# Retiming the PE and ScalarE work slots inside the scan turn: xn transposes, input projection, GLU value half and shared-expert gate projection

A Trainium2 kernel in raw Bass, reviewed for correctness before it was run.

## The reference

~~~python
import numpy as np
import jax
import jax.numpy as jnp
def _softmax(x, axis=-1):
    return jax.nn.softmax(x, axis=axis)
def _gelu(x):
    return jax.nn.gelu(x, approximate=True)
def _silu(x):
    return jax.nn.silu(x)
def _sigmoid(x):
    return jax.nn.sigmoid(x)
def _layernorm(x, axis=-1, eps=1e-05):
    m = jnp.mean(x, axis=axis, keepdims=True)
    v = jnp.var(x, axis=axis, keepdims=True)
    return (x - m) / jnp.sqrt(v + eps)
def _scatter_add(tgt, idx, src, axis=0):
    return tgt.at[idx].add(src)
def _segment_sum(src, seg, n):
    return jax.ops.segment_sum(src, seg, n)
kernel_name = 'mk_seq_preln_d1_jaxref_r4_4eb185'
def setup_inputs(seed: int=0):
    np.random.seed(seed)
    _w = jnp.asarray
    def _L0_attn_setup():
        import jax, jax.numpy as jnp
        import numpy as np
        D_MODEL = 256
        D_STATE = 16
        D_CONV = 4
        EXPAND = 2
        D_INNER = EXPAND * D_MODEL
        DT_RANK = D_MODEL // 16
        B_, L_ = (2, 256)
        def _selective_scan(u, dt, A, Bm, Cm, D):
            dA = jnp.exp(dt[..., None] * A)
            dBu = (dt * u)[..., None] * Bm[:, :, None, :]
            def step(h, inp):
                dA_t, dBu_t = inp
                h = dA_t * h + dBu_t
                return (h, h)
            h0 = jnp.zeros((u.shape[0], u.shape[2], A.shape[1]), u.dtype)
            _, hs = jax.lax.scan(step, h0, (dA.swapaxes(0, 1), dBu.swapaxes(0, 1)))
            y = jnp.einsum('lbdn,bln->bld', hs, Cm)
            return y + u * D
        key = jax.random.key(seed)
        ks = jax.random.split(key, 8)
        s = 0.02
        A_log = jnp.log(jnp.tile(jnp.arange(1, D_STATE + 1, dtype=jnp.float32)[None, :], (D_INNER, 1)))
        return {'x': jax.random.normal(ks[0], (B_, L_, D_MODEL), jnp.float32), 'ln_g': jnp.ones((D_MODEL,), jnp.float32), 'ln_b': jnp.zeros((D_MODEL,), jnp.float32), 'in_proj_w': jax.random.normal(ks[1], (2 * D_INNER, D_MODEL), jnp.float32) * s, 'conv_w': jax.random.normal(ks[2], (D_INNER, 1, D_CONV), jnp.float32) * s, 'conv_b': jnp.zeros((D_INNER,), jnp.float32), 'x_proj_w': jax.random.normal(ks[3], (DT_RANK + 2 * D_STATE, D_INNER), jnp.float32) * s, 'dt_proj_w': jax.random.normal(ks[4], (D_INNER, DT_RANK), jnp.float32) * s, 'dt_proj_b': jnp.full((D_INNER,), -4.6, jnp.float32), 'A_log': A_log, 'D': jnp.ones((D_INNER,), jnp.float32), 'out_proj_w': jax.random.normal(ks[5], (D_MODEL, D_INNER), jnp.float32) * s, 'glu_w': jax.random.normal(ks[6], (2 * D_MODEL, D_MODEL), jnp.float32) * s, 'glu_b': jnp.zeros((2 * D_MODEL,), jnp.float32)}
    _L0_attn_in = _L0_attn_setup()
    def _L0_ffn_setup():
        import jax, jax.numpy as jnp
        import numpy as np
        TOP_K = 8
        CAPACITY = 128
        def _silu(x):
            return x * jax.nn.sigmoid(x)
        key = jax.random.key(seed)
        ks = jax.random.split(key, 7)
        B, S, H, E, I, Is = (2, 256, 256, 64, 128, 512)
        s = 0.05
        return {'hidden_states': jax.random.normal(ks[0], (B, S, H), jnp.float32), 'gate_w': jax.random.normal(ks[1], (H, E), jnp.float32) * s, 'shared_gate_w': jax.random.normal(ks[2], (H, 1), jnp.float32) * s, 'shared_gate_up_w': jax.random.normal(ks[3], (H, 2 * Is), jnp.float32) * s, 'shared_down_w': jax.random.normal(ks[4], (Is, H), jnp.float32) * s, 'expert_gate_up_w': jax.random.normal(ks[5], (E, H, 2 * I), jnp.float32) * s, 'expert_down_w': jax.random.normal(ks[6], (E, I, H), jnp.float32) * s}
    _L0_ffn_in = _L0_ffn_setup()
    _d = {'L0_attn_x': _L0_attn_in['x'], 'L0_attn_ln_g': _L0_attn_in['ln_g'], 'L0_attn_ln_b': _L0_attn_in['ln_b'], 'L0_attn_in_proj_w': _L0_attn_in['in_proj_w'], 'L0_attn_conv_w': _L0_attn_in['conv_w'], 'L0_attn_conv_b': _L0_attn_in['conv_b'], 'L0_attn_x_proj_w': _L0_attn_in['x_proj_w'], 'L0_attn_dt_proj_w': _L0_attn_in['dt_proj_w'], 'L0_attn_dt_proj_b': _L0_attn_in['dt_proj_b'], 'L0_attn_A_log': _L0_attn_in['A_log'], 'L0_attn_D': _L0_attn_in['D'], 'L0_attn_out_proj_w': _L0_attn_in['out_proj_w'], 'L0_attn_glu_w': _L0_attn_in['glu_w'], 'L0_attn_glu_b': _L0_attn_in['glu_b'], 'L0_ffn_gate_w': _L0_ffn_in['gate_w'], 'L0_ffn_shared_gate_w': _L0_ffn_in['shared_gate_w'], 'L0_ffn_shared_gate_up_w': _L0_ffn_in['shared_gate_up_w'], 'L0_ffn_shared_down_w': _L0_ffn_in['shared_down_w'], 'L0_ffn_expert_gate_up_w': _L0_ffn_in['expert_gate_up_w'], 'L0_ffn_expert_down_w': _L0_ffn_in['expert_down_w']}
    _x0 = _d['L0_attn_x']
    _d['L0_attn_x'] = jax.random.normal(jax.random.fold_in(jax.random.key(seed), 1), (32, 512, 256), dtype=_x0.dtype)
    del _x0
    return _d
def reference(L0_attn_x, L0_attn_ln_g, L0_attn_ln_b, L0_attn_in_proj_w, L0_attn_conv_w, L0_attn_conv_b, L0_attn_x_proj_w, L0_attn_dt_proj_w, L0_attn_dt_proj_b, L0_attn_A_log, L0_attn_D, L0_attn_out_proj_w, L0_attn_glu_w, L0_attn_glu_b, L0_ffn_gate_w, L0_ffn_shared_gate_w, L0_ffn_shared_gate_up_w, L0_ffn_shared_down_w, L0_ffn_expert_gate_up_w, L0_ffn_expert_down_w):
    def _L0_attn_ref(x, ln_g, ln_b, in_proj_w, conv_w, conv_b, x_proj_w, dt_proj_w, dt_proj_b, A_log, D, out_proj_w, glu_w, glu_b):
        import jax, jax.numpy as jnp
        import numpy as np
        D_MODEL = 256
        D_STATE = 16
        D_CONV = 4
        EXPAND = 2
        D_INNER = EXPAND * D_MODEL
        DT_RANK = D_MODEL // 16
        B_, L_ = (2, 256)
        def _selective_scan(u, dt, A, Bm, Cm, D):
            dA = jnp.exp(dt[..., None] * A)
            dBu = (dt * u)[..., None] * Bm[:, :, None, :]
            def step(h, inp):
                dA_t, dBu_t = inp
                h = dA_t * h + dBu_t
                return (h, h)
            h0 = jnp.zeros((u.shape[0], u.shape[2], A.shape[1]), u.dtype)
            _, hs = jax.lax.scan(step, h0, (dA.swapaxes(0, 1), dBu.swapaxes(0, 1)))
            y = jnp.einsum('lbdn,bln->bld', hs, Cm)
            return y + u * D
        skip = x
        mu = x.mean(-1, keepdims=True)
        var = x.var(-1, keepdims=True)
        xn = (x - mu) * jax.lax.rsqrt(var + 1e-05) * ln_g + ln_b
        xz = xn @ in_proj_w.T
        xp, z = (xz[..., :D_INNER], xz[..., D_INNER:])
        xc = jax.lax.conv_general_dilated(xp.transpose(0, 2, 1), conv_w, (1,), [(D_CONV - 1, 0)], dimension_numbers=('NCH', 'OIH', 'NCH'), feature_group_count=D_INNER)
        xc = jax.nn.silu((xc + conv_b[:, None]).transpose(0, 2, 1))
        x_dbl = xc @ x_proj_w.T
        dt = x_dbl[..., :DT_RANK]
        Bm = x_dbl[..., DT_RANK:DT_RANK + D_STATE]
        Cm = x_dbl[..., DT_RANK + D_STATE:]
        dt = jax.nn.softplus(dt @ dt_proj_w.T + dt_proj_b)
        A = -jnp.exp(A_log)
        y = _selective_scan(xc, dt, A, Bm, Cm, D)
        y = y * jax.nn.silu(z)
        m = y @ out_proj_w.T
        m = jax.nn.gelu(m, approximate=False)
        g = m @ glu_w.T + glu_b
        m = g[..., :D_MODEL] * jax.nn.sigmoid(g[..., D_MODEL:])
        return m + skip
    def _L0_ffn_ref(hidden_states, gate_w, shared_gate_w, shared_gate_up_w, shared_down_w, expert_gate_up_w, expert_down_w):
        import jax, jax.numpy as jnp
        import numpy as np
        TOP_K = 8
        CAPACITY = 128
        def _silu(x):
            return x * jax.nn.sigmoid(x)
        B, S, H = hidden_states.shape
        x = hidden_states.reshape(-1, H)
        T = x.shape[0]
        E = gate_w.shape[1]
        Is = shared_gate_up_w.shape[1] // 2
        I = expert_gate_up_w.shape[2] // 2
        gu = x @ shared_gate_up_w
        shared = _silu(gu[:, :Is]) * gu[:, Is:] @ shared_down_w
        shared = shared * jax.nn.sigmoid(x @ shared_gate_w)
        logits = x @ gate_w
        probs = jax.nn.softmax(logits.astype(jnp.float32), axis=-1)
        w, idx = jax.lax.top_k(probs, TOP_K)
        w = (w / jnp.sum(w, axis=-1, keepdims=True)).astype(x.dtype)
        e_flat = idx.reshape(-1)
        w_flat = w.reshape(-1)
        A = e_flat.shape[0]
        tok = jnp.arange(A) // TOP_K
        onehot = jax.nn.one_hot(e_flat, E, dtype=jnp.int32)
        pos = jnp.take_along_axis(jnp.cumsum(onehot, axis=0) - 1, e_flat[:, None], axis=1)[:, 0]
        slot = jnp.minimum(pos, CAPACITY)
        buf = jnp.zeros((E, CAPACITY + 1, H), x.dtype).at[e_flat, slot].set(x[tok])
        gu_e = jnp.einsum('ech,ehf->ecf', buf, expert_gate_up_w)
        act = _silu(gu_e[..., :I]) * gu_e[..., I:]
        out_e = jnp.einsum('eci,eih->ech', act, expert_down_w)
        y = out_e[e_flat, slot] * w_flat[:, None]
        y = jnp.where((pos < CAPACITY)[:, None], y, jnp.zeros_like(y))
        y = y.reshape(T, TOP_K, H).sum(axis=1)
        return (y + shared).reshape(B, S, H)
    x = L0_attn_x
    x = x + _L0_attn_ref(_layernorm(x, axis=-1), L0_attn_ln_g, L0_attn_ln_b, L0_attn_in_proj_w, L0_attn_conv_w, L0_attn_conv_b, L0_attn_x_proj_w, L0_attn_dt_proj_w, L0_attn_dt_proj_b, L0_attn_A_log, L0_attn_D, L0_attn_out_proj_w, L0_attn_glu_w, L0_attn_glu_b)
    x = x + _L0_ffn_ref(_layernorm(x, axis=-1), L0_ffn_gate_w, L0_ffn_shared_gate_w, L0_ffn_shared_gate_up_w, L0_ffn_shared_down_w, L0_ffn_expert_gate_up_w, L0_ffn_expert_down_w)
    return x
_drawn_inputs = setup_inputs
def setup_inputs(seed=0):
    import zlib
    import numpy as np
    out = dict(_drawn_inputs(seed))
    spreads = {'L0_attn_ln_g': (1.0, 0.6),
     'L0_attn_ln_b': (0.0, 0.8),
     'L0_attn_conv_b': (0.0, 0.8),
     'L0_attn_dt_proj_b': (-4.599999904632568, 0.6),
     'L0_attn_D': (1.0, 0.6),
     'L0_attn_glu_b': (0.0, 2.0)}
    factors = {'L0_attn_in_proj_w': 8.0,
     'L0_attn_conv_w': 8.0,
     'L0_attn_x_proj_w': 8.0,
     'L0_attn_dt_proj_w': 8.0,
     'L0_attn_A_log': 8.0,
     'L0_attn_out_proj_w': 8.0,
     'L0_attn_glu_w': 8.0,
     'L0_ffn_gate_w': 31.326,
     'L0_ffn_expert_gate_up_w': 28.235,
     'L0_ffn_expert_down_w': 28.307,
     'L0_ffn_shared_gate_w': 8.0,
     'L0_ffn_shared_gate_up_w': 8.0,
     'L0_ffn_shared_down_w': 8.0}
    for name, (base, spread) in spreads.items():
        noise = np.random.default_rng([zlib.crc32(name.encode()), seed]).standard_normal(out[name].shape)
        drawn = base * np.exp(spread * noise) if base else spread * noise
        out[name] = jnp.asarray(drawn.astype(out[name].dtype))
    for name, factor in factors.items():
        out[name] = (out[name] * factor).astype(out[name].dtype)
    return out
~~~

## The kernel before

This version passed the check below.

Parts that the change does not touch are left out, as marked.

~~~python
from contextlib import ExitStack
import concourse.bass as bass
from concourse import mybir
F32 = mybir.dt.float32
BF16 = mybir.dt.bfloat16
I32 = mybir.dt.int32
ACT = mybir.ActivationFunctionType
ALU = mybir.AluOpType
AX = mybir.AxisListType
P = 128
B, L, DM = 32, 512, 256
T = B * L
NT = L // P
FM = DM // P
DI = 2 * DM
J = DI // P
N = 16
R = 16
TAPS = 4
PAD = TAPS - 1
E, CAP, TOPK = 64, 128, 8
IS = 512
KS = IS // P
IE = 128
ROW = DM + E
TILES = T // P
EPS = 1e-5
HR = 4
PREP_T, PREP_X, PREP_Z, PREP_S, PREP_D, PREP_USES = 0, 2, 6, 10, 11, 15
(POST_M, POST_G, POST_V, POST_MT, POST_XT, POST_R, POST_SG,
 POST_SG2, POST_C, POST_SU, POST_SU2, POST_DN, POST_USES) = range(13)
def mamba_moe(nc, x, vectors, in_wT, conv_w, x_wT, dt_wT, a_log, out_wT, glu_wT, router_w, sgu_w, sdown_w, egu_w, edown_w, out, counts, table, ends):
    ctx = ExitStack()
    with ctx:
        def sb(name, shape, dt=F32):
            return ctx.enter_context(nc.sbuf_tensor(name, shape, dt))
        def sem(name):
            return ctx.enter_context(nc.semaphore(name))
# ... lines 39 to 96 left out
        ER = 4
        IR = 8
# ... lines 99 to 115 left out
        ps = ctx.enter_context(nc.psum_tensor("ps", [P, 8, L], F32))
# ... lines 117 to 399 left out
        def _(act):
# ... lines 401 to 485 left out
            def prep_at(p, h, at):
                for f in range(FM):
                    if at == T_AT[f]:
                        read_xnT(p, f)
                for j in range(J):
                    if at == X_AT[j]:
                        read_xp(p, j)
                    if at == Z_AT[j]:
# ... lines 494 to 504 left out
            def post_at(q, h, at):
# ... lines 506 to 511 left out
                if at == EXP_AT:
                    router_exp(q)
                if at == SG_AT[1]:
                    read_gates(q, 0)
                if at == C_AT:
                    read_counts(q, h)
                if at == SG_AT[3]:
                    read_gates(q, 1)
                if at == HID_AT:
# ... lines 521 to 577 left out
        def _(pe):
# ... lines 579 to 697 left out
            def prep_at(p, at):
                for f in range(FM):
                    if at == T_AT[f]:
                        turn_xn(p, f)
                for j in range(J):
                    if at == X_AT[j]:
                        project_in(p, PREP_X + j, j)
                    if at == Z_AT[j]:
# ... lines 706 to 711 left out
            def post_at(q, h, at):
# ... lines 713 to 715 left out
                for f in range(FM):
                    if at == G_AT[f]:
                        project_glu(q, POST_G, 1, f)
                    if at == V_AT[f]:
                        project_glu(q, POST_V, 0, f)
                if at == MT_AT:
# ... lines 722 to 728 left out
                for k in range(KS):
                    if at == SG_AT[k]:
                        shared_up(q, (POST_SG, POST_SG2)[k // 2], k, k % 2)
                    if at == SU_AT[k]:
# ... lines 733 to 854 left out
                normalise(ln1, 1, p, xn, xn)
            def conv(p, j):
                dve.wait_ge(prep_read, p * PREP_USES + PREP_X + j + 1)
                if j == 0:
                    wait(dve, summed, (p - 1) * N + 1)
                dve.tensor_scalar(xc[:, j, :], xpad[:, j, 0:L], cw_sb[:, j, 0:1], cb_sb[:, j:j + 1],
                                  ALU.mult, ALU.add).then_inc(conv_step, 1)
                for k in range(1, TAPS):
                    dve.wait_ge(conv_step, (p * J + j) * TAPS + k)
                    dve.scalar_tensor_tensor(xc[:, j, :], xpad[:, j, k:k + L], cw_sb[:, j, k:k + 1], xc[:, j, :],
                                             ALU.mult, ALU.add).then_inc(conv_step, 1)
            def gate_y(q, h):
                dve.wait_ge(summed, (q + 1) * N)
                dve.wait_ge(z_ready, q + 1)
                dve.tensor_tensor(sz[h][:, :, :], ybank, sz[h][:, :, :], ALU.mult).then_inc(y_read, 1)
            def glu(q):
                dve.wait_ge(post_full, q * POST_USES + POST_V + 1)
                dve.wait_ge(post_read, q * POST_USES + POST_G + 1)
                for f in range(FM):
                    i = dve.scalar_tensor_tensor(sg[:, f, :], pobank[:, f, :], gb_sb[:, f:f + 1], sg[:, f, :],
                                                 ALU.add, ALU.mult)
                i.then_inc(post_read, 1)
            def add_m(q, h):
                dve.wait_ge(post_full, q * POST_USES + POST_MT + 1)
                dve.wait_ge(xs_ready, 16 * q + 16)
                dve.tensor_tensor(x1[:, :, :], po_tok, xs[h][:, :, :], ALU.add).then_inc(post_read, 1)
            def moments_x1(q):
                dve.wait_ge(post_read, q * POST_USES + POST_MT + 1)
                moments(ln2, 2, q, x1)
            def norm_x1(q):
                wait(dve, rows_stored, 16 * q)
                normalise(ln2, 2, q, x1, rows)
            def read_logits(q):
                dve.wait_ge(post_full, q * POST_USES + POST_R + 1)
                dve.tensor_copy(lg[:, :, :], pobank[:, 0, :].rearrange("p (i c) -> p i c", i=NT)[:, :, 0:E + 1])\
                    .then_inc(post_read, 1)
                dve.wait_ge(post_read, q * POST_USES + POST_R + 1)
                dve.tensor_reduce(negmax, lg[:, :, 0:E], AX.X, ALU.max, negate=True).then_inc(route, 2)
            def choose(q):
                at = [q * ROUTES + 2]
                def link(i):
                    i.then_inc(route, 1)
                    at[0] = at[0] + 1
                    wait_apart(dve, route, at[0])
                def wide(t, w):
                    return t.unsqueeze(2).broadcast_to([P, NT, w])
                dve.wait_ge(exp_ready, q + 1)
                dve.reciprocal(rsum, esum)
                link(dve.tensor_scalar(gate_s, eg, 1.0, None, ALU.add))
                dve.reciprocal(gate_s, gate_s)
                link(dve.tensor_tensor(pr[:, :, :], pr[:, :, :], wide(rsum, E), ALU.mult))
                for i in range(NT):
                    k = dve.max(top[:, i, :], pr[:, i, :])
                link(k)
                for i in range(NT):
                    dve.match_replace(rep[:, i, :], top[:, i, :], pr[:, i, :], -1.0)
                link(dve.tensor_reduce(s8, top[:, :, :], AX.X, ALU.add))
                dve.reciprocal(s8, s8)
                link(dve.tensor_tensor(rep[:, :, :], rep[:, :, :], pr[:, :, :], ALU.not_equal))
                link(dve.tensor_copy(maskb[:, :, :], rep[:, :, :]))
                link(dve.tensor_tensor(pr[:, :, :], pr[:, :, :], rep[:, :, :], ALU.mult))
                dve.tensor_tensor(rows[:, :, DM:ROW], pr[:, :, :], wide(s8, E), ALU.mult).then_inc(route, 1)
            def mul_up(q, k):
                dve.wait_ge(post_full, q * POST_USES + POST_SU + k + 1)
                if k == 0:
                    dve.wait_ge(hid_ready, q + 1)
                dve.tensor_tensor(hid[:, 2 * k:2 * k + 2, :], pobank, hid[:, 2 * k:2 * k + 2, :], ALU.mult)\
                    .then_inc(post_read, 1)
            def add_shared(q):
                dve.wait_ge(post_full, q * POST_USES + POST_DN + 1)
                for i in range(NT):
                    k = dve.scalar_tensor_tensor(outb[:, i * DM:(i + 1) * DM], po_tok[:, i, :], gate_s[:, i:i + 1],
                                                 x1[:, i, :],
                                                 ALU.mult, ALU.add)
                k.then_inc(post_read, 1)
            def after_step(q, h, n):
                if n == UP_SLOTS[0]:
                    mul_up(q, 0)
                if n == UP_SLOTS[1]:
                    mul_up(q, 1)
                if n == GLU_SLOT:
                    glu(q)
                if n == ADD_SLOT:
                    add_m(q, h)
                    moments_x1(q)
                if n == LN2_SLOT:
                    norm_x1(q)
                if n == LOGIT_SLOT:
                    read_logits(q)
                if n == CHOOSE_SLOT:
                    choose(q)
            def turn(b, h, prep, post, finish):
                p, q = b + 1, b - 1
                for n in range(N):
                    g = b * N + n
                    dve.wait_ge(decay_ready, g + 1)
                    dve.wait_ge(input_ready, g + 1)
                    dve.tensor_tensor_scan(hs[:, n % HR].rearrange("p j l -> p (j l)"),
                                           decay[:, n % 2].rearrange("p j l -> p (j l)"),
                                           hs[:, n % HR].rearrange("p j l -> p (j l)"), 0.0, ALU.mult, ALU.add)\
                        .then_inc(state_ready, 1)
                    if post:
                        if n == 0:
                            gate_y(q, 1 - h)
                    dve.wait_ge(state_ready, g + 1)
                    dve.wait_ge(c_copied, g + 1)
                    dve.tensor_tensor(hs[:, n % HR], hs[:, n % HR],
                                      c_all[:, n % 2, :].unsqueeze(1).broadcast_to([P, J, L]), ALU.mult)\
                        .then_inc(readout_ready, 1)
                    if finish and n == END_SLOT:
                        add_shared(q - 1)
                    if prep:
                        if n == 1:
                            norm_x(p)
                        if n == 2:
                            norm_again(p)
                        for j in range(J):
                            if n == CONV_SLOTS[j]:
                                conv(p, j)
                    if post:
                        after_step(q, 1 - h, n)
                    if n == N - 1 and not (isinstance(b, int) and b + 2 >= B):
                        moments_x(p + 1)
            moments_x(0)
            norm_x(0)
            norm_again(0)
            for j in range(J):
                conv(0, j)
            moments_x(1)
            turns(dve, turn)
            add_shared(B - 2)
            gate_y(B - 1, 1)
            for n in range(N):
                after_step(B - 1, 1, n)
            def find_tiles(c):
                es = slice(c * CHUNK, (c + 1) * CHUNK)
                dve.wait_ge(ends_back[c], 16)
                dve.tensor_scalar(ends3[:, es, :], ends3[:, es, :], slot[:, 0:1], None, ALU.is_le)\
                    .then_inc(slot_step, 1)
                dve.wait_ge(slot_step, 5 * c + 1)
                dve.tensor_reduce(tau[:, es], ends3[:, es, :], AX.X, ALU.add).then_inc(slot_step, 1)
                dve.wait_ge(slot_step, 5 * c + 2)
                dve.tensor_scalar(first[:, es], tau[:, es], float(P), None, ALU.mult).then_inc(slot_step, 1)
                dve.scalar_tensor_tensor(loc[:, es], tau[:, es], float(TILES - 1), row_of[:, es], ALU.min, ALU.add)\
                    .then_inc(slot_step, 1)
                dve.wait_ge(slot_step, 5 * c + 4)
                dve.tensor_copy(idx_tile[:, es], loc[:, es]).then_inc(slot_step, 1)
                dve.wait_ge(slot_step, 5 * c + 5)
            def tile_index(e, k):
                dve.tensor_copy(ring_tile[k], idx_tile[:, bass.ds(e, 1)]).then_inc(tile_ready, 1)
            def find_token(e, k, turn):
                dve.wait_ge(t_gathered[k], turn * 16 + 16)
                dve.tensor_scalar(tile_counts[k], tile_counts[k], slot[:, 0:1], None, ALU.is_le).then_inc(find_step, 1)
                dve.wait_ge(find_step, 3 * e + 1)
                dve.tensor_reduce(token[k % 2], tile_counts[k], AX.X, ALU.add).then_inc(find_step, 1)
                dve.wait_ge(find_step, 3 * e + 2)
                dve.tensor_tensor(token[k % 2], token[k % 2], first[:, bass.ds(e, 1)], ALU.add)\
                    .then_inc(find_step, 1)
                dve.wait_ge(find_step, 3 * e + 3)
                dve.tensor_scalar(ring_in[k], token[k % 2], float(T - 1), None, ALU.min)
                wait(dve, e_scattered, (e - IR + 1) * 16)
                dve.tensor_scalar(ring_out[k], token[k % 2], slot_pad[:, 0:1], None, ALU.min)\
                    .then_inc(ring_ready, 1)
            def expert(e, k):
                r = k % ER
                dve.wait_ge(e_act, e + 1)
                wait(dve, e_o, e - 1)
                dve.tensor_tensor(hid_e[r % 2], ps[:, 2 + r % 2, IE:2 * IE], act_e[r % 2], ALU.mult).then_inc(e_hid, 1)
                dve.wait_ge(e_o, e + 1)
                dve.wait_ge(ring_ready, e + 1)
                dve.tensor_scalar(res_e[r], ps[:, 4 + r % 2, 0:DM], got[r][:, bass.ds(e + DM, 1)], None, ALU.mult)\
                    .then_inc(e_res, 1)
            def step(e, k, turn):
                expert(e, k)
                if not (isinstance(e, int) and e + AHEAD + 1 >= E):
                    find_token(e + AHEAD + 1, (k + AHEAD + 1) % IR, turn if k + AHEAD + 1 < IR else turn + 1)
                if not (isinstance(e, int) and e + TILE_AHEAD + 1 >= E):
                    tile_index(e + TILE_AHEAD + 1, (k + TILE_AHEAD + 1) % IR)
            dve.wait_ge(consts, 8)
            find_tiles(0)
            for e in range(TILE_AHEAD + 1):
                tile_index(e, e)
            add_shared(B - 1)
            for e in range(AHEAD + 1):
                find_token(e, e, 0)
            for e in range(IR):
                step(e, e, 0)
                if 1 <= e < CHUNKS:
                    find_tiles(e)
            with dve.Fori(1, E // IR - 1) as it:
                for k in range(IR):
                    step(it * IR + k, k, it)
            for e in range(E - IR, E):
                step(e, e % IR, E // IR - 1)
CHUNK = 16
CHUNKS = E // CHUNK
AHEAD, TILE_AHEAD = 3, 6
ROUTES, MASK_STEP = 10, 8
CONSTS, MADE = 9, 9
LOADS = 14
T_AT = (3, 1), (3, 3)
X_AT = (4, 1), (4, 3), (5, 2), (6, 1)
CONV_SLOTS = 5, 5, 6, 8
Z_AT = (6, 2), (7, 1), (7, 2), (8, 1)
SILU_AT = (8, 3)
PX_AT = (9, 2), (9, 3)
D_AT = (10, 1), (10, 2), (11, 1), (11, 2)
SPLIT_SLOT = 11
SOFT_AT = (11, 3), (12, 2)
STEP_SLOT = 12
DTU_SLOT = 13
M_AT = (1, 2), (1, 3), (1, 3), (2, 1)
G_AT = (3, 2), (3, 3)
V_AT = (4, 2), (4, 3)
GLU_SLOT = 6
MT_AT = (7, 1)
ADD_SLOT = 7
LN2_SLOT = 8
XT_AT = (8, 3)
R_AT = (9, 2)
LOGIT_SLOT = 10
EXP_AT = (10, 3)
CHOOSE_SLOT = 11
SG_AT = (10, 3), (11, 1), (11, 3), (12, 1)
C_AT = (12, 2)
HID_AT = (13, 2)
SU_AT = (13, 1), (13, 2), (14, 3), (15, 1)
UP_SLOTS = 14, 15
DN_AT = (15, 3), (0, 1), (0, 1), (0, 1)
END_SLOT = 1
def kernel(**inputs):
    import concourse.bacc as bacc
    import numpy as np
    from concourse.bass_utils import run_bass_kernel_spmd as run
    nc = bacc.Bacc("TRN2", target_bir_lowering=False, num_devices=1)
    a, f = "L0_attn_", "L0_ffn_"
    vectors = np.concatenate([np.asarray(inputs[a + v]).reshape(-1, P).T for v in (
        "ln_g", "ln_b", "conv_b", "dt_proj_b", "D", "glu_b")], axis=1)
    laid = {
        "x": inputs[a + "x"], "vectors": vectors,
        "in_wT": np.asarray(inputs[a + "in_proj_w"]).T, "conv_w": inputs[a + "conv_w"],
        "x_wT": np.asarray(inputs[a + "x_proj_w"]).T, "dt_wT": np.asarray(inputs[a + "dt_proj_w"]).T,
        "a_log": inputs[a + "A_log"], "out_wT": np.asarray(inputs[a + "out_proj_w"]).T,
        "glu_wT": np.asarray(inputs[a + "glu_w"]).T,
        "router_w": np.concatenate([inputs[f + "gate_w"], inputs[f + "shared_gate_w"]], axis=1),
        "sgu_w": inputs[f + "shared_gate_up_w"], "sdown_w": inputs[f + "shared_down_w"],
        "egu_w": inputs[f + "expert_gate_up_w"], "edown_w": inputs[f + "expert_down_w"],
    }
    arrays, args = {}, []
    for name, v in laid.items():
        v = np.ascontiguousarray(v)
        arrays[name] = v
        args.append(nc.dram_tensor(name, v.shape, mybir.dt.from_np(v.dtype), kind="ExternalInput").ap())
    args.append(nc.dram_tensor("out", [T + CAP, DM], F32, kind="ExternalOutput").ap())
    args.append(nc.dram_tensor("counts", [E, T], F32, kind="Internal").ap())
    args.append(nc.dram_tensor("table", [T, ROW], F32, kind="Internal").ap())
    args.append(nc.dram_tensor("ends", [E * TILES], F32, kind="Internal").ap())
    mamba_moe(nc, *args)
    r = run(nc, [arrays], core_ids=[0])
    return r.results[0]["out"][0:T].reshape(B, L, DM)
~~~

## The change

Each turn of the state scan has sixteen steps with sub-slots. The next tile's preparation and the previous tile's post-processing are threaded through those sub-slots on PE and ScalarE. The change starts the transposes of the normalised input and the `xp` projections earlier, so that the convolutions in slots 5 to 8 find their inputs waiting. One GLU matmul and the last shared-gate matmul also move by one sub-slot, to spread PE work more evenly around the new positions.

~~~diff
--- before.py
+++ after.py
@@ -1051,10 +1051,10 @@
 AHEAD, TILE_AHEAD = 3, 6
 ROUTES, MASK_STEP = 10, 8
 CONSTS, MADE = 9, 9
 LOADS = 14
-T_AT = (3, 1), (3, 3)
-X_AT = (4, 1), (4, 3), (5, 2), (6, 1)
+T_AT = (2, 3), (3, 1)
+X_AT = (3, 3), (4, 2), (5, 1), (5, 3)
 CONV_SLOTS = 5, 5, 6, 8
 Z_AT = (6, 2), (7, 1), (7, 2), (8, 1)
 SILU_AT = (8, 3)
 PX_AT = (9, 2), (9, 3)
@@ -1064,9 +1064,9 @@
 STEP_SLOT = 12
 DTU_SLOT = 13
 M_AT = (1, 2), (1, 3), (1, 3), (2, 1)
 G_AT = (3, 2), (3, 3)
-V_AT = (4, 2), (4, 3)
+V_AT = (4, 1), (4, 3)
 GLU_SLOT = 6
 MT_AT = (7, 1)
 ADD_SLOT = 7
 LN2_SLOT = 8
@@ -1074,9 +1074,9 @@
 R_AT = (9, 2)
 LOGIT_SLOT = 10
 EXP_AT = (10, 3)
 CHOOSE_SLOT = 11
-SG_AT = (10, 3), (11, 1), (11, 3), (12, 1)
+SG_AT = (10, 3), (11, 1), (11, 3), (12, 2)
 C_AT = (12, 2)
 HID_AT = (13, 2)
 SU_AT = (13, 1), (13, 2), (14, 3), (15, 1)
 UP_SLOTS = 14, 15
~~~

## The check

The check is the build for the chip, then a run in the instruction-level simulator with its race detector on. The run must end, and the outputs must be finite and agree with the reference within bounds. The ways it can end:

A. it passes
B. a data race: two accesses to the same memory (SBUF, PSUM or DRAM) that nothing orders, a PSUM bank conflict among them
C. a semaphore race: a wait that different increments can meet, or an increment or clear that is not ordered with a wait and can change what the wait sees
D. deadlock or hang: instructions wait on each other for ever, whether the build finds the cycle, the simulator stops, or the run times out
E. NaN or inf turns up in an output or on the way
F. wrong values: finite, but they differ from the reference by more than the check allows
G. a read of memory that was never written or still holds another tile's data, or an access out of bounds
H. the build refuses the kernel: no space, an operand or instruction that the hardware rules do not allow, or a check of the builder such as low-precision accumulation
I. the chip stops the program with an error

## The review, before the run

The edit touches only the slot tables. The questions are whether each engine still issues the uses of each shared PSUM area in the order the counters assume, and whether any engine now waits for something that comes later in its own queue.

**Prep order.** `prep_read` is waited on as `p * PREP_USES + PREP_X + j + 1`, so uses must run T, X, Z, S, D. The new positions are T (2,3), (3,1); X (3,3), (4,2), (5,1), (5,3); then Z from (6,2). The order holds.

**Transposes at (2,3).** The second normalisation is `if n == 2: norm_again(p)`, after DVE's scan and readout of step 2. PE and ScalarE therefore wait in (2,3) for DVE work of the same slot. The passing version already has this pattern: `XT_AT = (8, 3)` with `LN2_SLOT = 8` on PE, and `EXP_AT = (10, 3)` with `LOGIT_SLOT = 10` on ScalarE. No new cycle is visible.

**Convolution.** `conv` still waits on `prep_read`, and the X reads now come earlier than `CONV_SLOTS`. The previous tile's convolutions and `xnT` readers ended around slot 8 of the preceding turn. Safe as far as shown.

**GLU.** The order is G (3,2), (3,3), then V (4,1), (4,3). `glu` waits on both `POST_V + 1` full and `POST_G + 1` read, and V still follows G. X and V no longer share (4,3). The shared slot (3,3) was already used by T and G.

**Shapes, dtypes, numerics.** No operand or arithmetic changes. Total increments per turn are unchanged.

**Least trusted: `SG_AT[3]` against `C_AT`.** The last gate matmul moves from (12,1) to (12,2), and `C_AT = (12, 2)`. The tie is broken by the order of the `if` statements.

ScalarE's `post_at` tests `if at == C_AT: read_counts(q, h)` before `if at == SG_AT[3]: read_gates(q, 1)`. Previously (12,1) came first and the textual order did not matter. Now `read_counts` is issued ahead of `read_gates(q, 1)`.

The post area is handed over in the order `POST_SG` = 6, `POST_SG2` = 7, `POST_C` = 8. Take q = 0 and count:

- Uses M, G, V, MT, XT, R and SG are filled and read, so `post_read` = 7.
- `read_counts` is in omitted lines. By the pattern of every shown reader, it must wait for `post_full` >= `POST_C + 1` = 9.
- The count matmul is also omitted. If it reuses the post area, as its place in the list says, it must wait until SG2 has been read, which is `post_read` >= 8.
- The eighth `post_read` can come only from `read_gates(q, 1)`, which now sits behind `read_counts` in ScalarE's queue.

The Trainium skill's PSUM page says ScalarE's queue is strict FIFO, so the later read cannot overtake.

PE's own tie order does not rescue this. If SG[3] precedes the count, `post_full` stops at 8, the count waits for `post_read` 8 and ScalarE waits for 9. If the count comes first, `post_full` stops at 7 and the SG[3] matmul is stuck behind the count as well. The room in PE's omitted lines, just before `for k in range(KS)`, suggests the count does come first. Both orders close a cycle.

DVE then stops too. Its next scan steps need `decay_ready` and `c_copied`, and `mul_up` needs `post_full` >= `POST_SU + 1` = 10. The stall appears in the first turn with a post tile, around slot 12, before any output is complete.

A pass would require the count to use PSUM outside the post area, or `read_counts` not to wait for its fill. Neither fits `POST_C` being a numbered use. If the waits were missing, a race or wrong values would appear instead.

Chances: A 6%, B 3%, C 2%, D 85%, E 0.5%, F 2%, G 0.5%, H 0.5%, I 0.5%.

Forecast: D

## The result

The version deadlocked.

~~~text
DeadlockException: Deadlock detected!
simulate(): machine quiescent with 42 timeline(s) still parked — deadlock:
  core 0 I-1873: parked on SemWait { wait: SyncWait { sync_type: semaphore, id: 114, ant_name: Some("post_full"), wait_mode: sem_ge_imm, wait_value: Some(9), wait_reg: None }, receive_overhead_ns: 4 }
  core 0 I-3744: parked on DeviceAcquire { device: Engine { engine: PE, component: WAIT_STAGE }, role: OTHER, parts: DeviceParts { mask: 65535, mode: 0 } }
  core 0 I-3744: parked on SemWait { wait: SyncWait { sync_type: semaphore, id: 115, ant_name: Some("post_read"), wait_mode: sem_ge_imm, wait_value: Some(8), wait_reg: None }, receive_overhead_ns: 29 }
  core 0 I-3745: parked on DeviceAcquire { device: Engine { engine: PE, component: WAIT_STAGE }, role: OTHER, parts: DeviceParts { mask: 65535, mode: 0 } }
  core 0 I-3746: parked on DeviceAcquire { device: Engine { engine: PE, component: WAIT_STAGE }, role: OTHER, parts: DeviceParts { mask: 65535, mode: 0 } }
  core 0 I-3747: parked on DeviceAcquire { device: Engine { engine: PE, component: WAIT_STAGE }, role: OTHER, parts: DeviceParts { mask: 65535, mode: 0 } }
  core 0 I-3748: parked on DeviceAcquire { device: Engine { engine: PE, component: WAIT_STAGE }, role: OTHER, parts: DeviceParts { mask: 65535, mode: 0 } }
  core 0 I-3749: parked on DeviceAcquire { device: Engine { engine: PE, component: WAIT_STAGE }, role: OTHER, parts: DeviceParts { mask: 65535, mode: 0 } }
  core 0 I-3750: parked on DeviceAcquire { device: Engine { engine: PE, component: WAIT_STAGE }, role: OTHER, parts: DeviceParts { mask: 65535, mode: 0 } }
  core 0 I-3752: parked on DeviceAcquire { device: Engine { engine: PE, component: WAIT_STAGE }, role: OTHER, parts: DeviceParts { mask: 65535, mode: 0 } }
  core 0 I-3758: parked on DeviceAcquire { device: Engine { engine: PE, component: ISSUE_QUEUE }, role: OTHER, parts: DeviceParts { mask: 65535, mode: 0 } }
  core 0 I-3758: parked on DeviceAcquire { device: Engine { engine: PE, component: SEQ }, role: OTHER, parts: DeviceParts { mask: 65535, mode: 0 } }
  core 0 I-494: parked on SemWait { wait: SyncWait { sync_type: semaphore, id: 125, ant_name: Some("b_copied"), wait_mode: sem_ge_imm, wait_value: Some(33), wait_reg: None }, receive_overhead_ns: 8 }
  core 0 I-5909: parked on SemWait { wait: SyncWait { sync_type: semaphore, id: 128, ant_name: Some("decay
~~~

## The repair

A later version passed the same check. Against the failing version:

~~~diff
--- before.py
+++ after.py
@@ -1069,19 +1069,19 @@
 GLU_SLOT = 6
 MT_AT = (7, 1)
 ADD_SLOT = 7
 LN2_SLOT = 8
 XT_AT = (8, 3)
 R_AT = (9, 2)
 LOGIT_SLOT = 10
 EXP_AT = (10, 3)
 CHOOSE_SLOT = 11
-SG_AT = (10, 3), (11, 1), (11, 3), (12, 2)
+SG_AT = (10, 3), (11, 1), (11, 3), (12, 1)
 C_AT = (12, 2)
 HID_AT = (13, 2)
 SU_AT = (13, 1), (13, 2), (14, 3), (15, 1)
 UP_SLOTS = 14, 15
 DN_AT = (15, 3), (0, 1), (0, 1), (0, 1)
 END_SLOT = 1
 def kernel(**inputs):
     import concourse.bacc as bacc
     import numpy as np
~~~

## Why

**The fault.** The entry `SG_AT = (10, 3), (11, 1), (11, 3), (12, 2)` puts the last shared-gate position on the same sub-slot as `C_AT = (12, 2)`. When two positions are equal, the order of the `if` statements decides which work an engine issues first.

**Code order on ScalarE.** In ScalarE's `post_at`, `if at == C_AT:` with `read_counts(q, h)` stands above `if at == SG_AT[3]:` with `read_gates(q, 1)`. With `SG_AT[3]` at (12, 1) the earlier position ruled. With both at (12, 2), `read_counts` enters the queue first and `read_gates(q, 1)` stands behind it.

**The numbers.** The tuple ending in `range(13)` gives `POST_SG` = 6, `POST_SG2` = 7, `POST_C` = 8, `POST_SU` = 9 and `POST_USES` = 12. The printed readers wait for `q * POST_USES + use + 1`.

- The parked wait on `post_full` has value 9. With 12 uses per tile that is q = 0 and use 8, the count. The body of `read_counts` is left out, but this is the wait that its place in the list calls for.
- PE's I-3744 is parked on `post_read` with value 8, meaning that uses 0 to 7 must have been read. That fits the writer of use 8, which may not overwrite the shared area before `POST_SG2` has been read.

**The cycle.**

- The holder of the eighth `post_read` is `read_gates(q, 1)`, which stands behind `read_counts` on ScalarE. It cannot issue until `post_full` reaches 9.
- The ninth `post_full` needs the count on PE. It cannot issue until `post_read` reaches 8.

Each increment sits behind the other wait, so neither comes. Other PE instructions, I-3745 to I-3750 and I-3752 among them, are parked for PE's `WAIT_STAGE`. The `b_copied` wait and the cut-off line beginning `decay` show other work stopped as well. Those are consequences by this account; their own chains are not traced here.

**The repair.** Its single changed line puts `SG_AT[3]` back to (12, 1). Now `read_gates(q, 1)` is issued one sub-slot before `read_counts`, whatever the order of the `if` statements. If the count on PE is placed by `C_AT` too, in lines not shown, PE likewise issues the fourth gate projection before the count. The gate read brings `post_read` to 8, the count then runs, `post_full` reaches 9 and `read_counts` proceeds.

This cures the ordering. No wait is removed or loosened.

**Lines that have nothing to do with it.** The new `T_AT`, the new `X_AT` and `V_AT = (4, 1), (4, 3)` are still in the version that passed, so they are innocent.

**What is not settled.** PE's `post_at` is left out in part, between `if at == MT_AT:` and the `for k in range(KS):` loop and again after `if at == SU_AT[k]:`, so it is not shown whether PE issues the count before or after the fourth gate projection when they tie. `post_full` therefore stands at 7 or at 8. Both close the cycle, because the missing read is behind `read_counts` either way. The tool names no engine for I-1873; that it belongs to ScalarE is read from the code.

## On a chip

Yes, the kernel would hang on a chip, since the queues of two engines wait for each other's semaphore increments. This rests on the printed code, the two parked waits and the Trainium skill: "PSUM — Partial Sum Buffer" gives ScalarE a strict FIFO and says that matmuls start in program order, and "Debugging Trainium Hangs" names an unsatisfiable set of semaphore waits as a cause of hangs. No chip run is shown.

## The review in hindsight

The review was right in letter, place and numbers. The deciding step was to see that `SG_AT[3]` and `C_AT` had become equal and then to read the tie in ScalarE's `post_at`: "Now `read_counts` is issued ahead of `read_gates(q, 1)`."

It then counted uses and predicted a reader waiting for `post_full` 9 and a writer waiting for `post_read` 8, with q = 0. The tool printed exactly those two values.

It also tried both possible tie orders on PE, which were not visible, and showed that each one closes the cycle. That made the forecast independent of PE's tie order; it still rested on the waits inferred for the omitted bodies of `read_counts` and the count. Its further guess that "the count does come first" on PE is not confirmed by the run, but nothing rested on it.

It judged the T, X and V moves safe, and the repaired version, which keeps them, passed.

## What to carry to other kernels

When work is placed by a table of slots and dispatched by a chain of `if at == ...` tests, check every moved entry for equality with any other entry. At a tie the textual order decides, and each engine has its own chain.

Where several uses share one PSUM area under a running "full" count and a running "read" count, each engine must issue its part of the uses in the numbered order. One swapped pair on an in-order queue can put each count's next increment behind a wait on the other count.
